# A change to a kernel

A Trainium2 kernel in raw Bass. Each change is traced through the code before it is run; then its result is given, and at the end why.

## The inputs

The reference program's inputs, by name, type and shape:

~~~text
x: float32 [8, 512, 512]
ctx_768: float32 [8, 77, 384]
L0_xattn_Wq: float32 [512, 512]
L0_xattn_Wk: float32 [384, 512]
L0_xattn_Wv: float32 [384, 512]
L0_xattn_Wo: float32 [512, 512]
L0_xattn_bo: float32 [512]
L0_ffn_clip_x: float32 [1]
L0_ffn_clip_down: float32 [1]
L0_ffn_w_gate: float32 [1408, 512]
L0_ffn_w_up: float32 [1408, 512]
L0_ffn_w_down: float32 [512, 1408]
~~~

## The kernel

This version passes the check below.

~~~python
import concourse.bass as bass
from concourse import mybir
from contextlib import ExitStack
class Chain:
    def __init__(self, nc, ctx):
        self.nc, self.ctx = nc, ctx
        self.sems, self.count = {}, {}
        self.queue = {k: [] for k in ("pe", "act", "dve", "pool", "sp")}
        self.seen = {k: {} for k in self.queue}
    def add(self, engine, fn, waits=(), sig=None, by=1):
        need = []
        for tok in waits:
            if tok is None:
                continue
            name, value = tok
            if self.seen[engine].get(name, 0) < value:
                self.seen[engine][name] = value
                need.append((self.sems[name], value))
        sem = None
        if sig is not None:
            if sig not in self.sems:
                self.sems[sig] = self.ctx.enter_context(self.nc.semaphore(sig))
                self.count[sig] = 0
            sem = self.sems[sig]
            self.count[sig] += by
        self.queue[engine].append((need, fn, sem, by))
        return (sig, self.count[sig]) if sig is not None else None
    def dma(self, engine, out, in_, waits, sig):
        f32, f32r = mybir.dt.float32, mybir.dt.float32r
        out, in_ = (v.bitcast(f32) if v.dtype == f32r else v for v in (out, in_))
        return self.add(engine, lambda e: e.dma_start(out, in_), waits, sig, 16)
    def run(self, engine, e):
        for need, fn, sem, by in self.queue[engine]:
            for s, v in need:
                e.wait_ge(s, v)
            ins = fn(e)
            if sem is not None:
                ins.then_inc(sem, by)
class Tokens(dict):
    def get(self, key):
        return None if isinstance(key, int) and key < 0 else self[key]
def block_kernel(nc, x, xT, ctxT, Wq, Wk, Wv, Wo, bo, clip_x, clip_h, w_gate, w_up, w_down, out):
    f32, f32r, bf16 = mybir.dt.float32, mybir.dt.float32r, mybir.dt.bfloat16
    ALU, ACT, AX = mybir.AluOpType, mybir.ActivationFunctionType, mybir.AxisListType
    NB, L, H, D, I = 8, 77, 8, 512, 1408
    NT, NI = 32, 11
    HL = H * L
    MAGIC = 12582912.0
    EPS = 1e-5
    DEPTH = 6
    ctx = ExitStack()
    with ctx:
        c = Chain(nc, ctx)
        add, dma = c.add, c.dma
        def sb(stack, name, shape, dt=f32):
            return stack.enter_context(nc.sbuf_tensor(name, shape, dt))
        def dram(name, shape, dt):
            return nc.dram_tensor(name, shape, dt, kind="Internal").ap()
        kd = dram("k_blocks", (NB, 128, 1232), f32)
        vd = dram("v_halves", (NB * L, 2, D), f32)
        x1d = dram("x1_rows", (NT, 128, D), f32)
        n2d = dram("n2_rows", (NT, 128, D), f32)
        wgud = dram("wgu_ints", (128, 4, 2 * I), bf16)
        wdd = dram("wd_ints", (128, NI, D), bf16)
        hd = dram("h_spill", (2, 128, NI * 512), f32)
        identF = sb(ctx, "identF", [128, 128])
        identB = sb(ctx, "identB", [128, 128], bf16)
        ones = sb(ctx, "ones", [128, 128])
        bob = sb(ctx, "bob", [128, D])
        sdb = sb(ctx, "sdb", [128, D])
        r8 = sb(ctx, "r8", [128, NT])
        va = sb(ctx, "va", [128, NT])
        vb = sb(ctx, "vb", [128, NT])
        r2 = sb(ctx, "r2", [128, NT])
        mr2 = sb(ctx, "mr2", [128, NT])
        mhalf = sb(ctx, "mhalf", [128, 1])
        magic = sb(ctx, "magic", [128, 1])
        amx = sb(ctx, "amx", [128, NT])
        hmx = sb(ctx, "hmx", [128, NB * NI])
        mv1 = sb(ctx, "mv1", [128, NT, 2])
        mv2 = sb(ctx, "mv2", [128, NT, 2])
        bn1 = sb(ctx, "bn1", [128, 2, 6])
        bn2 = sb(ctx, "bn2", [128, 2, 6])
        wmx = sb(ctx, "wmx", [128, 26])
        wsc = sb(ctx, "wsc", [128, 26])
        wiv = sb(ctx, "wiv", [128, 26])
        fsc = sb(ctx, "fsc", [128, 22])
        mx8 = sb(ctx, "mx8", [128, 2, H])
        sm8 = sb(ctx, "sm8", [128, 2, H])
        rs8 = sb(ctx, "rs8", [128, 2, H])
        clips = sb(ctx, "clips", [1, 2])
        sge = sb(ctx, "sge", [1, 2])
        sgp = sb(ctx, "sgp", [1, 2])
        sg = sb(ctx, "sg", [1, 2])
        warm = sb(ctx, "warm", [1, 2])
        gcol = sb(ctx, "gcol", [128, 2])
        gtop = sb(ctx, "gtop", [1, 2])
        gsc = sb(ctx, "gsc", [1, 2, 2])
        g2 = sb(ctx, "g2", [128, 2, 2])
        early = ExitStack()
        wqs = sb(early, "wqs", [128, 2, 4, D], f32r)
        xTr = sb(early, "xTr", [128, 4, 512])
        xTs = sb(early, "xTs", [128, 2, 4, 512], f32r)
        XR = 9
        xn = sb(early, "xn", [128, XR, D])
        wos = sb(early, "wos", [128, 2, 4, D], f32r)
        setup = ExitStack()
        wkr = sb(setup, "wkr", [128, 3, D])
        ctr = sb(setup, "ctr", [128, 3, NB * L])
        wks = sb(setup, "wks", [128, 2, 3, D], f32r)
        wqr = sb(setup, "wqr", [128, 4, D])
        wvr = sb(setup, "wvr", [128, 3, D])
        wor = sb(setup, "wor", [128, 4, D])
        cts = sb(setup, "cts", [128, 2, 3, NB * L], f32r)
        wvs = sb(setup, "wvs", [128, 2, 3, D], f32r)
        vst = sb(setup, "vst", [128, 2, 2, D], f32r)
        kst = sb(setup, "kst", [128, NB, 2, 4, 2 * L], f32r)
        setup.close()
        late = ExitStack()
        UR = 3
        P = sb(late, "P", [128, UR, 640])
        kbd = sb(late, "kbd", [128, 2, 2, 4, 2 * L], f32r)
        qs = sb(late, "qs", [128, 2, 2, 4, 512], f32r)
        RR = 3
        os_ = sb(late, "os", [128, 2, 4, 512], f32r)
        x1 = sb(late, "x1", [128, RR, D])
        n2 = sb(late, "n2", [128, RR, D])
        vbd = sb(late, "vbd", [128, 2, 8, 128], f32r)
        pts = sb(late, "pts", [128, 2, 5, 512], f32r)
        wraw = sb(late, "wraw", [128, 2, I])
        wint = sb(late, "wint", [128, I], bf16)
        wstg = sb(late, "wstg", [128, NI, 128], bf16)
        late.close()
        early.close()
        tail = ExitStack()
        wgu = sb(tail, "wgu", [128, 4 * 2 * I], bf16)
        n2b = sb(tail, "n2b", [128, 2, 4, D])
        qb = sb(tail, "qb", [128, 4, D], bf16)
        nT = sb(tail, "nT", [128, 2, 4, 512], bf16)
        SR = 3
        sil = sb(tail, "sil", [128, SR, 512])
        wd = sb(tail, "wd", [128, NI, D], bf16)
        h = sb(tail, "h", [128, DEPTH, NI, 512])
        tail.close()
        QO = ctx.enter_context(nc.psum_tensor("QO", [128, 1024], f32))
        SP = ctx.enter_context(nc.psum_tensor("SP", [128, 1024], f32))
        PTP = ctx.enter_context(nc.psum_tensor("PTP", [128, 1024], f32))
        WOP = ctx.enter_context(nc.psum_tensor("WOP", [128, 512], f32))
        MI = ctx.enter_context(nc.psum_tensor("MI", [128, 512], f32))
        state = {"use": 0, "lo": []}
        def three(ps, pairs):
            def fn(e):
                n = len(pairs)
                for i, (lh, ll, rh, rl) in enumerate(pairs):
                    e.matmul(ps, lh, rh, start=(i == 0), stop=False)
                    e.matmul(ps, lh, rl, start=False, stop=False)
                    m = e.matmul(ps, ll, rh, start=False, stop=(i == n - 1))
                return m
            return fn
        def qo_product(pairs_of, width, rows, waits, outs, out_waits):
            n = state["use"]
            state["use"] += 1
            bank = QO[0:rows, (n % 2) * 512:(n % 2) * 512 + width]
            free = state["lo"][n - 2] if n >= 2 else None
            t = add("pe", three(bank, pairs_of), [free, *waits], "qo_mm")
            for k, (view, hi, lo) in enumerate(outs(bank)):
                th = add("act", lambda e, a=hi, b=view: e.activation(a, b, ACT.Copy), [t, *out_waits],
                         "qo_hi")
                tl = add("dve", lambda e, a=lo, b=view, h_=hi: e.tensor_tensor(
                    a, b, h_.bitcast(f32), ALU.subtract), [th, *out_waits], "qo_lo")
                last = (th, tl)
            state["lo"].append(last[1])
            return last
        def copy(engine, dst, src, waits, sig):
            if engine == "act":
                return add("act", lambda e: e.activation(dst, src, ACT.Copy), waits, sig)
            return add(engine, lambda e: e.tensor_copy(dst, src), waits, sig)
        def less(engine, dst, a, b, waits, sig):
            return add(engine, lambda e: e.tensor_tensor(dst, a, b.bitcast(f32), ALU.subtract), waits, sig)
        t_wq = dma("sp", wqr[:, :, :], Wq.rearrange("(k p) n -> p k n", p=128), [], "ld_wq")
        t_ctx = dma("sp", ctr[:, :, :], ctxT.rearrange("(k p) n -> p k n", p=128), [], "ld_ctx")
        t_wk = dma("sp", wkr[:, :, :], Wk.rearrange("(k p) n -> p k n", p=128), [], "ld_wk")
        xT_v = xT.rearrange("(k p) n -> p k n", p=128)
        def load_xT(b, waits):
            return dma("sp", xTr[:, :, :], xT_v[:, :, b * 512:(b + 1) * 512], waits, "ld_xT")
        t_xT = {0: load_xT(0, [])}
        t_wv = dma("sp", wvr[:, :, :], Wv.rearrange("(k p) n -> p k n", p=128), [], "ld_wv")
        x_v = x.rearrange("(t p) d -> t p d", p=128)
        t_xn = Tokens()
        def load_xn(n, waits):
            t_xn[n] = dma("sp", xn[:, n % XR, :], x_v[n], waits, f"ld_xn{n % XR}")
        load_xn(0, [])
        t_wo = dma("sp", wor[:, :, :], Wo.rearrange("(k p) n -> p k n", p=128), [], "ld_wo")
        for n in range(1, 4):
            load_xn(n, [])
        t_bo = dma("sp", bob[:, :], bo.partition_broadcast(128), [], "ld_bo")
        dma("act", clips[0:1, 0:1], clip_x.rearrange("(a n) -> a n", a=1), [], "ld_clip")
        t_clip = dma("act", clips[0:1, 1:2], clip_h.rearrange("(a n) -> a n", a=1), [], "ld_clip")
        t_ones = add("pool", lambda e: e.memset(ones[:, :], 1.0), [], "c_one")
        t_kz = add("pool", lambda e: e.memset(kst[:, :, :, :, :].bitcast(f32), 0.0), [], "c_kz")
        t_mh = add("pool", lambda e: e.memset(mhalf[:, :], -0.5), [], "c_mh")
        t_mg = add("pool", lambda e: e.memset(magic[:, :], MAGIC), [], "c_mg")
        t_id = []
        for m in (identF, identB):
            t = add("pool", lambda e, m=m: e.memset(m[:, :], 0.0), [], "c_id")
            t_id.append(add("pool", lambda e, m=m: e.affine_select(
                out=m[:, :], in_=m[:, :], compare_op=ALU.not_equal, fill=1.0, base=0,
                pattern=[[-1, 128]], channel_multiplier=1), [t], "c_id"))
        t_idF, t_idB = t_id
        def colsum(e):
            for k in range(4):
                m = e.matmul(WOP[:, :], ones[:, :], wqr[:, k, :], start=(k == 0), stop=(k == 3))
            return m
        t_cs = add("pe", colsum, [t_ones, t_wq], "wq_sum")
        for k in range(3):
            t = copy("act", cts[:, 0, k, :], ctr[:, k, :], [t_ctx], "sp_hi")
            t_ctxl = less("dve", cts[:, 1, k, :], ctr[:, k, :], cts[:, 0, k, :], [t], "sp_lo")
        for k in range(3):
            t = copy("act", wks[:, 0, k, :], wkr[:, k, :], [t_wk], "sp_hi")
            t_wkl = less("dve", wks[:, 1, k, :], wkr[:, k, :], wks[:, 0, k, :], [t], "sp_lo")
        t_k = {}
        def k_part(half, j):
            s = slice(half * 308, half * 308 + 308)
            w = slice(j * 128, j * 128 + 128)
            b4 = slice(4 * half, 4 * half + 4)
            pairs = [(wks[:, 0, k, w], wks[:, 1, k, w], cts[:, 0, k, s], cts[:, 1, k, s])
                     for k in range(3)]
            last = qo_product(pairs, 308, 128, [t_ctxl, t_wkl], lambda bank: [
                (bank[64 * g:64 * g + 64, :].rearrange("p (b l) -> p b l", b=4),
                 kst[64 * g:64 * g + 64, b4, 0, j, L * g:L * g + L],
                 kst[64 * g:64 * g + 64, b4, 1, j, L * g:L * g + L]) for g in range(2)], [t_kz])
            if j == 3:
                for b0, b1 in ((0, 1), (1, 4)) if half == 0 else ((4, 8),):
                    t = dma("sp", kd[b0:b1].rearrange("b p n -> p b n"),
                            kst[:, b0:b1].rearrange("p b a j n -> p b (a j n)"), list(last), f"st_k{b0}")
                    for b in range(b0, b1):
                        t_k[b] = t
            return last[1]
        t_wql, t_xTs = [], {0: []}
        for m in range(8):
            if m < 4:
                t = add("dve", lambda e, k=m: e.scalar_tensor_tensor(
                    out=wqr[:, k, :], in0=WOP[:, :], scalar=-1.0 / D, in1=wqr[:, k, :],
                    op0=ALU.mult, op1=ALU.add), [t_cs], "wq_c")
            t_kl = k_part(m // 4, m % 4)
            if m < 4:
                t = copy("act", wqs[:, 0, m, :], wqr[:, m, :], [t], "sp_hi")
                t_wql = [less("pool", wqs[:, 1, m, :], wqr[:, m, :], wqs[:, 0, m, :], [t], "wq_lo")]
            elif m < 6:
                for k, eng in ((2 * (m - 4), "dve"), (2 * (m - 4) + 1, "pool")):
                    t = copy("act", xTs[:, 0, k, :], xTr[:, k, :], [t_xT[0]], "xT_hi")
                    t = less(eng, xTs[:, 1, k, :], xTr[:, k, :], xTs[:, 0, k, :], [t], "xT_lo_" + eng)
                    t_xTs[0] = t_xTs[0][-1:] + [t]
        t_c = ("wq_c", 4)
        t_v = Tokens()
        def v_rows(r):
            m = min(128, NB * L - r * 128)
            w = slice(r * 128, r * 128 + m)
            pairs = [(cts[:, 0, k, w], cts[:, 1, k, w], wvs[:, 0, k, :], wvs[:, 1, k, :])
                     for k in range(3)]
            last = qo_product(pairs, 512, m, [t_wvl, t_ctxl], lambda bank: [
                (bank, vst[0:m, r % 2, 0, :], vst[0:m, r % 2, 1, :])], [t_v.get(r - 2)])
            t_v[r] = dma("sp", vd[r * 128:r * 128 + m], vst[0:m, r % 2], list(last), f"st_v{r % 2}")
        t_qh, t_S, t_sub, t_PT, t_PV, t_pl, t_Wo = [Tokens() for _ in range(7)]
        t_kb, t_vb, t_exp, t_norm, t_r8, t_xb, t_x1, t_x1s, t_n2, t_n2s, t_am, t_mv2, t_r2 = [
            Tokens() for _ in range(13)]
        t_bn1, t_qlo, t_oss, t_st2, t_wmx, t_wsc = [Tokens() for _ in range(6)]
        def q_chunk(b, m):
            w = slice(m * 128, m * 128 + 128)
            pairs = [(wqs[:, 0, k, w], wqs[:, 1, k, w], xTs[:, 0, k, :], xTs[:, 1, k, :])
                     for k in range(4)]
            reuse = t_S.get(4 * (b - 2) + 3)
            last = qo_product(pairs, 512, 128, [*t_wql, *t_xTs[b]], lambda bank: [
                (bank, qs[:, b % 2, 0, m, :], qs[:, b % 2, 1, m, :])],
                [reuse, t_wkl, t_ctxl, *t_wql, t_wvl, t_wol])
            t_qlo[b] = last[1]
            t_qh[b, m] = ("qo_mm", c.count["qo_mm"])
        def load_kb(b):
            t_kb[b] = dma("sp", kbd[:, b % 2].rearrange("p a j n -> p (a j n)"), kd[b],
                          [t_k[b], t_S.get(4 * (b - 2) + 3), t_kl], f"ld_kb{b % 2}")
        BLOCKS = [(0, 0), (1, 0), (1, 1), (2, 1), (2, 2), (3, 2), (3, 3), (4, 3)]
        def load_vb(b):
            at = 0
            while at < HL:
                hh, l0, ch, p0 = at // L, at % L, at // 128, at % 128
                n = min(L - l0, 128 - p0)
                blk = BLOCKS.index((ch, hh // 2))
                t = dma("sp", vbd[p0:p0 + n, :, blk, (hh % 2) * 64:(hh % 2) * 64 + 64],
                        vd[b * L + l0:b * L + l0 + n, :, hh * 64:hh * 64 + 64],
                        [t_v[(b * L + L - 1) // 128], t_v[b * L // 128], t_PV.get(b - 1), t_vz], "ld_vb")
                at += n
            t_vb[b] = t
        def S(n):
            b, t = n // 4, n % 4
            w = slice(t * 128, t * 128 + 128)
            def fn(e):
                for j in range(4):
                    o = SP[:, (j // 2) * 512 + (j % 2) * 154:(j // 2) * 512 + (j % 2) * 154 + 154]
                    e.matmul(o, qs[:, b % 2, 0, j, w], kbd[:, b % 2, 0, j, :], start=(j % 2 == 0),
                             stop=False, skip_group_check=True)
                    e.matmul(o, qs[:, b % 2, 0, j, w], kbd[:, b % 2, 1, j, :], start=False,
                             stop=False, skip_group_check=True)
                    m = e.matmul(o, qs[:, b % 2, 1, j, w], kbd[:, b % 2, 0, j, :], start=False,
                                 stop=True, skip_group_check=True)
                return m
            t_S[n] = add("pe", fn, [t_qlo[b], t_kb[b], t_sub.get(n - 1)], "S_mm")
        S4 = SP[:, :].rearrange("p (a c) -> p a c", a=2)[:, :, 0:308].rearrange(
            "p a (h l) -> p a h l", h=4)
        t_mx, t_ag1, t_sum, t_rec = [Tokens() for _ in range(4)]
        def soft_max(n):
            mx = mx8[:, n % 2, :].rearrange("p (a h) -> p a h", a=2)
            t_mx[n] = add("dve", lambda e: e.reduce_max(mx, S4, AX.X), [t_S[n], t_sub.get(n - 2)],
                          "sm_max")
        def soft_sub(n):
            u = P[:, n % UR, 0:HL].rearrange("p (a h l) -> p a h l", a=2, h=4)
            mb = mx8[:, n % 2, :].rearrange("p (a h) -> p a h", a=2).unsqueeze(3).broadcast_to(
                [128, 2, 4, L])
            t_sub[n] = add("dve", lambda e: e.tensor_tensor(u, S4, mb, ALU.subtract),
                           [t_mx[n], t_PT.get(n - UR), t_kl], "sm_sub")
        def soft_exp(n):
            t_exp[n] = add("act", lambda e: e.activation(P[:, n % UR, 0:HL], P[:, n % UR, 0:HL], ACT.Exp,
                                                         scale=r8[:, n:n + 1]),
                           [t_sub[n], t_r8[n]], "sm_exp")
        def soft_sum(n):
            u = P[:, n % UR, 0:HL].rearrange("p (h l) -> p h l", h=H)
            t_sum[n] = add("dve", lambda e: e.reduce_sum(sm8[:, n % 2, :], u, AX.X), [t_exp[n]], "sm_sum")
        def soft_rec(n):
            t_rec[n] = add("dve", lambda e: e.reciprocal(rs8[:, n % 2, :], sm8[:, n % 2, :]),
                           [t_sum[n], t_norm.get(n - 2)], "sm_rec")
        def soft_norm(n):
            u = P[:, n % UR, 0:HL].rearrange("p (h l) -> p h l", h=H)
            rb = rs8[:, n % 2, :].unsqueeze(2).broadcast_to([128, H, L])
            t_norm[n] = add("pool", lambda e: e.tensor_tensor(u, u, rb, ALU.mult), [t_rec[n]], "sm_nrm")
        def PT(n):
            b, t = n // 4, n % 4
            def fn(e):
                for k in range(5):
                    m = e.transpose(PTP[:, k * 128:k * 128 + 128], P[:, n % UR, k * 128:k * 128 + 128],
                                    identF[:, :])
                return m
            t_PT[n] = add("pe", fn, [t_norm[n], t_pl.get(n - 1), t_pz, t_idF], "PT")
        def PT_halves(n):
            b, t = n // 4, n % 4
            src = PTP[:, 0:640].rearrange("p (k c) -> p k c", k=5)
            w = slice(t * 128, t * 128 + 128)
            th = copy("act", pts[:, 0, :, w], src, [t_PT[n], t_PV.get(b - 1), t_v[2], t_k[0], t_k[1], t_k[4]], "PT_hi")
            t_pl[n] = less("dve", pts[:, 1, :, w], src, pts[:, 0, :, w], [th], "PT_lo")
        def PV(b, j):
            pairs = [(vbd[:, 0, i, :], vbd[:, 1, i, :], pts[:, 0, ch, :], pts[:, 1, ch, :])
                     for i, (ch, jj) in enumerate(BLOCKS) if jj == j]
            last = qo_product(pairs, 512, 128, [t_pl[4 * b + 3], t_vb[b]], lambda bank: [
                (bank, os_[:, 0, j, :], os_[:, 1, j, :])], [t_Wo.get(4 * b - 1)] + t_flat)
            t_oss[b, j] = last[1]
            t_PV[b] = ("qo_mm", c.count["qo_mm"])
        def wo_bank(n):
            return {28: SP[:, 0:512], 29: SP[:, 512:1024], 31: PTP[:, 0:512]}.get(n, WOP[:, :])
        def wo(n):
            b, t = n // 4, n % 4
            w = slice(t * 128, t * 128 + 128)
            free = t_x1.get(n - 1) if n < 28 else (t_sub[31], None, t_x1[27], t_pl[31])[n - 28]
            for j in range(4):
                def fn(e, j=j):
                    e.matmul(wo_bank(n), os_[:, 0, j, w], wos[:, 0, j, :], start=(j == 0), stop=False)
                    e.matmul(wo_bank(n), os_[:, 0, j, w], wos[:, 1, j, :], start=False, stop=False)
                    return e.matmul(wo_bank(n), os_[:, 1, j, w], wos[:, 0, j, :], start=False,
                                    stop=(j == 3))
                t_Wo[n] = add("pe", fn, [t_oss[b, j], t_wol, free, t_c], "Wo_mm")
        def first_stats(n):
            t_bn1[n] = add("dve", lambda e: e.bn_stats(out=bn1[:, n % 2, :], in_=xn[:, n % XR, :]),
                           [t_xn[n]], "st1")
        def first_aggr(n):
            t_ag1[n] = add("dve", lambda e: e.bn_aggr(out=mv1[:, n, :], in_=bn1[:, n % 2, :]),
                           [t_bn1[n]], "ag1")
        def first_scale(n):
            t1 = add("pool", lambda e: e.tensor_scalar(va[:, n:n + 1], mv1[:, n, 1:2], EPS, 64.0,
                                                       ALU.add, ALU.mult), [t_ag1[n]], "va")
            t_r8[n] = add("pool", lambda e: e.tensor_tensor(r8[:, n:n + 1], va[:, n:n + 1], mhalf[:, :],
                                                            ALU.pow), [t1, t_mh], "r8")
        def first_bias(n):
            t_xb[n] = add("pool", lambda e: e.tensor_tensor(xn[:, n % XR, :], xn[:, n % XR, :],
                                                            bob[:, :], ALU.add), [t_bn1[n], t_bo], "xb")
        def residual(n):
            k = n % RR
            t_x1[n] = add("dve", lambda e: e.tensor_tensor(x1[:, k, :], wo_bank(n), xn[:, n % XR, :],
                                                           ALU.add),
                          [t_Wo[n], t_xb[n], t_x1s.get(n - RR), t_n2.get(n - RR)] + t_flat, "x1")
            t_x1s[n] = dma("sp", x1d[n], x1[:, k, :], [t_x1[n]], f"st_x1_{k}")
        def second_stats(n):
            t_st2[n] = add("dve", lambda e: e.bn_stats(out=bn2[:, n % 2, :], in_=x1[:, n % RR, :]),
                           [t_x1[n]], "st2")
        def second_aggr(n):
            t_mv2[n] = add("dve", lambda e: e.bn_aggr(out=mv2[:, n, :], in_=bn2[:, n % 2, :]), [t_st2[n]],
                           "ag2")
        def second_scale(n):
            t1 = add("pool", lambda e: e.tensor_scalar(vb[:, n:n + 1], mv2[:, n, 1:2], EPS, 1.0,
                                                       ALU.add, ALU.mult), [t_mv2[n]], "vb")
            t2 = add("pool", lambda e: e.tensor_tensor(r2[:, n:n + 1], vb[:, n:n + 1], mhalf[:, :],
                                                       ALU.pow), [t1, t_mh], "r2")
            t_r2[n] = add("pool", lambda e: e.tensor_scalar(mr2[:, n:n + 1], mv2[:, n, 0:1],
                                                            r2[:, n:n + 1], -1.0, ALU.mult, ALU.mult),
                          [t2], "mr2")
        def normed(n):
            k = n % RR
            t_n2[n] = add("act", lambda e: e.activation(n2[:, k, :], x1[:, k, :], ACT.Identity,
                                                        bias=mr2[:, n:n + 1], scale=r2[:, n:n + 1]),
                          [t_r2[n], t_n2s.get(n - RR), t_am.get(n - RR)], "n2")
            t_n2s[n] = dma("sp", n2d[n], n2[:, k, :], [t_n2[n]], f"st_n2_{k}")
        def largest(n):
            t_am[n] = add("dve", lambda e: e.tensor_reduce(amx[:, n:n + 1], n2[:, n % RR, :], AX.X,
                                                           ALU.max, apply_absolute_value=True),
                          [t_n2[n]], "amx")
        t_xhs = {}
        def split_hi(b, k):
            t_xhs[b, k] = copy("act", xTs[:, 0, k, :], xTr[:, k, :], [t_xT[b], t_qh[b - 1, 3]], "xT_hi")
        def split_lo(b, k):
            t_xTs[b] = [less("pool", xTs[:, 1, k, :], xTr[:, k, :], xTs[:, 0, k, :], [t_xhs[b, k]],
                             "xT_lo_pool")]
        wg_v = w_gate.rearrange("(r p) n -> r p n", p=128)
        wu_v = w_up.rearrange("(r p) n -> r p n", p=128)
        wd_v = w_down.rearrange("(r p) n -> r p n", p=128)
        t_wr, t_wy, t_wb, t_wt, t_we, t_ws, t_wiv = [Tokens() for _ in range(7)]
        t_we["last"] = t_ws["last"] = None
        def w_row(i):
            return (wg_v[i], 4) if i < 11 else (wu_v[i - 11], 4) if i < 22 else (wd_v[i - 22], NI)
        def w_load(i):
            src, n = w_row(i)
            t_wr[i] = dma("sp", wraw[:, i % 2, 0:n * 128], src, [t_wb.get(i - 2), t_k[0], t_k[1], t_k[4]],
                          f"ld_w{i % 2}")
        def w_top(i):
            v = wraw[:, i % 2, 0:w_row(i)[1] * 128]
            t_wmx[i] = add("dve", lambda e: e.tensor_reduce(wmx[:, i:i + 1], v, AX.X, ALU.max,
                                                            apply_absolute_value=True), [t_wr[i]], "w_mx")
        def w_scale(i):
            t_wsc[i] = add("dve", lambda e: e.tensor_scalar_mul(wsc[:, i:i + 1], wmx[:, i:i + 1],
                                                                1.0 / 127.0), [t_wmx[i]], "w_sc")
        def w_inverse(i):
            t_wiv[i] = add("dve", lambda e: e.reciprocal(wiv[:, i:i + 1], wsc[:, i:i + 1]), [t_wsc[i]],
                           "w_iv")
        def w_round(i):
            n = w_row(i)[1]
            v = wraw[:, i % 2, 0:n * 128]
            t_wy[i] = add("act", lambda e: e.activation(v, v, ACT.Identity, bias=magic[:, :],
                                                        scale=wiv[:, i:i + 1]), [t_wiv[i], t_mg], "w_y")
            t_wb[i] = add("pool", lambda e: e.tensor_scalar(wint[:, 0:n * 128], v, -MAGIC, 1.0, ALU.add,
                                                            ALU.mult), [t_wy[i], t_wt.get(i - 1)], "w_int")
        MIb = MI[:, :].bitcast(bf16)
        def w_turn(i, part):
            n = w_row(i)[1]
            k0, k1 = 8 * part, min(n, 8 * part + 8)
            def fn(e):
                for k in range(k0, k1):
                    m = e.transpose(MIb[:, (k - k0) * 128:(k - k0) * 128 + 128],
                                    wint[:, k * 128:k * 128 + 128], identB[:, :])
                return m
            t_wt[i] = add("pe", fn, [t_wb[i], t_idB, t_we.get("last")], "w_tr")
            t_we["last"] = add("act", lambda e: e.activation(
                wstg[:, k0:k1, :], MIb[:, 0:(k1 - k0) * 128].rearrange("p (k c) -> p k c", c=128),
                ACT.Copy), [t_wt[i], t_ws.get("last")], "w_ev")
            if k1 == n:
                dst = (wgud[:, :, i * 128:i * 128 + 128] if i < 22
                       else wdd[:, :, (i - 22) * 128:(i - 21) * 128])
                t_ws["last"] = dma("sp", dst, wstg[:, 0:n, :], [t_we["last"]], "st_w")
        for k in range(3):
            t = copy("act", wvs[:, 0, k, :], wvr[:, k, :], [t_wv], "wv_hi")
            t_wvl = less("dve", wvs[:, 1, k, :], wvr[:, k, :], wvs[:, 0, k, :], [t], "wv_lo")
        first_stats(0)
        first_aggr(0)
        first_scale(0)
        t_woh = copy("act", wos[:, 0], wor[:, :, :], [t_wo], "wo_hi")
        t_wol = None
        for m in range(4):
            q_chunk(0, m)
            if m in (1, 2):
                first_stats(m)
                first_aggr(m)
                first_scale(m)
        t_wol = less("pool", wos[:, 1], wor[:, :, :], wos[:, 0], [t_woh], "wo_lo")
        for n in range(3):
            first_bias(n)
        t_pz = add("pool", lambda e: e.memset(P[:, :, HL:640], 0.0), [t_kl], "c_pz")
        load_kb(0)
        t_xT[1] = load_xT(1, t_xTs[0])
        S(0)
        soft_max(0)
        soft_sub(0)
        soft_exp(0)
        soft_sum(0)
        soft_rec(0)
        v_rows(0)
        soft_norm(0)
        load_kb(1)
        v_rows(1)
        for k in range(4):
            split_hi(1, k)
            split_lo(1, k)
        v_rows(2)
        t_sge = add("act", lambda e: e.activation(sge[:, :], clips[:, :], ACT.Exp, scale=-1.0),
                    [t_clip], "sg_e")
        t_sg = add("dve", lambda e: e.tensor_scalar_add(sgp[:, :], sge[:, :], 1.0), [t_sge], "sg_p")
        t_sg = add("dve", lambda e: e.reciprocal(sg[:, :], sgp[:, :]), [t_sg], "sg")
        def attend(s):
            b, t = s // 4, s % 4
            on = {"s": s + 1 < NT, "x": s + 3 < NT, "wo": s >= 5, "n2": s >= 6, "w": 1 <= s < 27,
                  "turn": 2 <= s < 28, "pv": t == 0 and b >= 1}
            two = s >= 24 and on["turn"]
            def when(key, fn, *args):
                if on[key]:
                    fn(*args)
            def x_in():
                if s + 4 < NT:
                    load_xn(s + 4, [t_x1.get(s + 4 - XR)])
            if s < 26:
                w_load(s)
            if t == 0 and b + 2 < NB:
                t_xT[b + 2] = load_xT(b + 2, t_xTs[b + 1])
            if t == 0:
                when("n2", normed, s - 6)
                when("x", first_stats, s + 3)
                when("w", w_top, s - 1)
                when("x", first_aggr, s + 3)
                when("w", w_scale, s - 1)
                when("x", first_scale, s + 3)
                when("wo", wo, s - 5)
                when("wo", residual, s - 5)
                x_in()
                when("w", w_inverse, s - 1)
                when("wo", second_stats, s - 5)
                when("pv", PV, b - 1, 0)
                when("wo", second_aggr, s - 5)
                when("wo", second_scale, s - 5)
                if two:
                    w_turn(s - 2, 0)
                when("pv", PV, b - 1, 1)
                when("s", S, s + 1)
                when("s", soft_max, s + 1)
                when("s", soft_sub, s + 1)
                when("s", soft_exp, s + 1)
                when("pv", PV, b - 1, 2)
                PT(s)
                when("n2", largest, s - 6)
                when("s", soft_sum, s + 1)
                when("s", soft_rec, s + 1)
                when("pv", PV, b - 1, 3)
                if 1 <= b < NB:
                    load_vb(b)
                if 1 <= b and b + 1 < NB:
                    load_kb(b + 1)
                PT_halves(s)
            else:
                when("n2", normed, s - 6)
                when("s", S, s + 1)
                when("s", soft_max, s + 1)
                when("s", soft_sub, s + 1)
                when("s", soft_exp, s + 1)
                when("n2", largest, s - 6)
                when("w", w_top, s - 1)
                when("s", soft_sum, s + 1)
                when("w", w_scale, s - 1)
                when("s", soft_rec, s + 1)
                when("w", w_inverse, s - 1)
                if two:
                    w_turn(s - 2, 0)
                if b + 1 < NB and t < 3:
                    q_chunk(b + 1, t)
                    if t == 2:
                        q_chunk(b + 1, 3)
                when("wo", wo, s - 5)
                when("wo", residual, s - 5)
                x_in()
                when("x", first_stats, s + 3)
                when("wo", second_stats, s - 5)
                if t == 2 and b + 2 < NB:
                    for k in range(4):
                        split_hi(b + 2, k)
                PT(s)
                PT_halves(s)
                when("x", first_aggr, s + 3)
                when("wo", second_aggr, s - 5)
            if s == 0:
                v_rows(3)
            if s == 1:
                v_rows(4)
            when("s", soft_norm, s + 1)
            if t == 2 and b + 2 < NB:
                split_lo(b + 2, 0)
                split_lo(b + 2, 1)
            if t != 0:
                when("wo", second_scale, s - 5)
                when("x", first_scale, s + 3)
            when("x", first_bias, s + 3)
            if on["turn"]:
                w_turn(s - 2, 1 if two else 0)
            if on["w"]:
                w_round(s - 1)
            if t == 2 and b + 2 < NB:
                split_lo(b + 2, 2)
                split_lo(b + 2, 3)
            if t == 3 and b + 2 < NB:
                q_chunk(b + 2, 0)
            if s == 0:
                q_chunk(1, 0)
        for s in range(32):
            attend(s)
            if s == 1:
                gone = [t_v[4], t_v[3]]
                t_flat = [t_v[4], t_v[3], t_wol, ("qo_mm", c.count["qo_mm"])]
                t_vz = add("pool", lambda e: e.memset(vbd[:, :, :, :].bitcast(f32), 0.0),
                           gone + [t_k[0], t_k[1], t_k[4]], "c_vz")
                load_vb(0)
            if s == 28:
                for r in range(4):
                    dgt = wraw[:, 0, r * 128:r * 128 + 128]
                    t = add("dve", lambda e, r=r, dgt=dgt: e.tensor_scalar_mul(
                        dgt, identF[:, :], wsc[:, 22 + r:23 + r]),
                        [t_idF, t_wsc[25], t_wb[24], t_wb[25]], "dg")
                def spread(e):
                    for r in range(4):
                        m = e.matmul(MI[:, r * 128:r * 128 + 128], ones[:, :],
                                     wraw[:, 0, r * 128:r * 128 + 128], start=True, stop=True)
                    return m
                t = add("pe", spread, [t, t_we["last"]], "sd_mm")
                t_sdb = copy("dve", sdb[:, :], MI[:, :], [t], "sdb")
            if s == 31:
                gone = [t_S[31], *t_xTs[7], ("st_w", c.count["st_w"])]
                t_wgu = dma("sp", wgu[:, :], wgud.rearrange("p k n -> p (k n)"), gone, "ld_wgu")
        wo(27)
        normed(26)
        residual(27)
        second_stats(27)
        largest(26)
        PV(7, 0)
        second_aggr(27)
        second_scale(27)
        PV(7, 1)
        PV(7, 2)
        PV(7, 3)
        for n in range(28, NT):
            wo(n)
            normed(n - 1)
            residual(n)
            second_stats(n)
            if n > 28:
                largest(n - 2)
            second_aggr(n)
            second_scale(n)
        largest(30)
        normed(31)
        largest(31)
        add("act", lambda e: e.activation(warm[:, :], sge[:, :], ACT.Silu), [t_sge], "warm")
        def whole_scale(which, src, waits):
            a = add("dve", lambda e: e.reduce_max(gcol[:, which:which + 1], src, AX.X), waits, "g_col")
            a = add("pe", lambda e: e.transpose(MI[0:1, 0:128], gcol[:, which:which + 1], identF[:, :]),
                    [a, t_sdb], "g_tr")
            a = add("dve", lambda e: e.reduce_max(gtop[:, which:which + 1], MI[0:1, 0:128], AX.X),
                    [a], "g_top")
            a = add("dve", lambda e: e.tensor_scalar(gsc[:, which, 0:1], gtop[:, which:which + 1],
                                                     sg[:, which:which + 1], 1.0 / 127.0, ALU.mult,
                                                     ALU.mult), [a, t_sg], "g_s")
            a = add("dve", lambda e: e.reciprocal(gsc[:, which, 1:2], gsc[:, which, 0:1]), [a], "g_s")
            a = add("pe", lambda e: e.matmul(MI[:, 256:258], ones[0:1, :], gsc[:, which, :],
                                             start=True, stop=True), [a], "g_mm")
            return copy("dve", g2[:, which, :], MI[:, 256:258], [a], "g_out")
        t_nl = {}
        def load_n2(b, waits):
            for tt in range(4):
                t_nl[b, tt] = dma("sp", n2b[:, b % 2, tt, :], n2d[4 * b + tt], waits, f"ld_n2b{b % 2}{tt}")
        for b in range(2):
            load_n2(b, [t_S[31], *t_xTs[7]] + [t_n2s[4 * b + tt] for tt in range(4)])
        t_g1 = whole_scale(0, amx[:, :], [("amx", c.count["amx"])])
        t_fs = add("dve", lambda e: e.tensor_scalar_mul(fsc[:, :], wsc[:, 0:22], g2[:, 0, 0:1]),
                   [t_g1], "fsc")
        flown = [t_x1s[n] for n in range(28, 32)] + [t_n2s[n] for n in range(28, 32)]
        t_wdl = dma("sp", wd[:, :, :], wdd, flown + [t_g1, t_sdb, ("st_w", c.count["st_w"])], "ld_wd")
        PB = PTP[:, :].bitcast(bf16)
        t_q1, t_q2, t_qt, t_nT, t_g, t_u, t_sil, t_h, t_hm = [Tokens() for _ in range(9)]
        t_qd = Tokens()
        def quant(b, tt):
            n = 4 * b + tt
            v = n2b[:, b % 2, tt, :]
            if b == 0 and tt % 2 == 0:
                a = add("dve", lambda e: e.tensor_scalar(v, v, g2[:, 0, 1:2], MAGIC, ALU.mult, ALU.add),
                        [t_nl[b, tt], t_g1], "x_y0")
            else:
                a = add("act", lambda e: e.activation(v, v, ACT.Identity, bias=magic[:, :],
                                                      scale=g2[:, 0, 1:2]), [t_nl[b, tt], t_g1], "x_y")
            a = add("dve", lambda e: e.tensor_scalar(qb[:, tt, :], v, -MAGIC, 127.0, ALU.add, ALU.min),
                    [a, t_qt.get(n - 4)] + flown, "x_q")
            t_q1[n] = a
            t_qd[n] = add("dve", lambda e: e.tensor_scalar_max(qb[:, tt, :], qb[:, tt, :], -128.0),
                          [a], "x_q2")
        def turn(b, tt, engine="act"):
            n = 4 * b + tt
            def fn(e):
                for k in range(4):
                    m = e.transpose(PB[:, (n % 2) * 1024 + k * 128:(n % 2) * 1024 + k * 128 + 128],
                                    qb[:, tt, k * 128:k * 128 + 128], identB[:, :])
                return m
            t_qt[n] = add("pe", fn, [t_qd[n], t_nT.get(n - 2)], "x_tr")
            t_nT[n] = copy(engine, nT[:, b % 2, :, tt * 128:tt * 128 + 128],
                           PB[:, (n % 2) * 1024:(n % 2) * 1024 + 512].rearrange("p (k c) -> p k c", k=4),
                           [t_qt[n], t_u.get((b - 2) * NI + NI - 1)] + flown,
                           "x_T_" + engine)
        def ffn(b, ic):
            n = b * NI + ic
            wv_ = wgu[:, :].rearrange("p (k n) -> p k n", k=4)
            gp = QO[:, (n % 2) * 512:(n % 2) * 512 + 512]
            up = SP[:, (n % 2) * 512:(n % 2) * 512 + 512]
            def prod(ps, col):
                def fn(e):
                    for k in range(4):
                        m = e.matmul(ps, wv_[:, k, col:col + 128], nT[:, b % 2, k, :], start=(k == 0),
                                     stop=(k == 3))
                    return m
                return fn
            t_g[n] = add("pe", prod(gp, ic * 128), [t_nT[4 * b + 2], t_nT[4 * b + 3], t_wgu, t_sil.get(n - 2)], "g_mm1")
            t_u[n] = add("pe", prod(up, I + ic * 128), [t_h.get(n - 2)], "u_mm")
            t_sil[n] = add("act", lambda e: e.activation(sil[:, n % SR, :], gp, ACT.Silu,
                                                         scale=fsc[:, ic:ic + 1]),
                           [t_g[n], t_fs, t_h.get(n - SR)] + flown, "silu")
            hv = h[:, b % DEPTH, ic, :]
            t_h[n] = add("dve", lambda e: e.scalar_tensor_tensor(
                out=hv, in0=up, scalar=fsc[:, 11 + ic:12 + ic], in1=sil[:, n % SR, :], op0=ALU.mult,
                op1=ALU.mult), [t_u[n], t_sil[n], t_sp.get(b - DEPTH)], "h")
            t_hm[n] = add("dve", lambda e: e.tensor_reduce(hmx[:, n:n + 1], hv, AX.X, ALU.max,
                                                           apply_absolute_value=True), [t_h[n]], "hmx")
        t_sp = Tokens()
        for tt in range(4):
            quant(0, tt)
        for tt in range(4):
            turn(0, tt, ("dve", "act")[tt % 2])
        for b in range(NB):
            for ic in range(NI):
                ffn(b, ic)
                if b + 1 < NB and ic in (0, 2, 4, 6):
                    quant(b + 1, ic // 2)
                if b + 1 < NB and ic in (3, 5, 7, 9):
                    turn(b + 1, (ic - 3) // 2)
            if b + 2 < NB:
                load_n2(b + 2, [t_q1[4 * b + 3]] + [t_n2s[4 * (b + 2) + tt] for tt in range(4)])
            if b < 2:
                t_sp[b] = dma("sp", hd[b], h[:, b, :, :].rearrange("p k n -> p (k n)"),
                              [t_h[b * NI + NI - 1]], f"st_h{b}")
        t_g2 = whole_scale(1, hmx[:, :], [("hmx", c.count["hmx"])])
        t_sds = add("dve", lambda e: e.tensor_scalar_mul(sdb[:, :], sdb[:, :], g2[:, 1, 0:1]),
                    [t_g2, t_sdb], "sds")
        hq = wgu[:, :].rearrange("p (r k n) -> p r k n", r=2, k=NI)
        xo = n2b[:, :, :, :].rearrange("p a t n -> p (a t) n")
        out_v = out.rearrange("(t p) d -> t p d", p=128)
        order = [2, 3, 4, 5, 6, 7, 0, 1]
        where = {b: b % DEPTH for b in range(2, 8)}
        where[0], where[1] = 2, 3
        t_back, t_hy, t_hq, t_dn, t_om, t_oa, t_xl1, t_os = [Tokens() for _ in range(8)]
        def load_x1(m):
            n = 4 * order[m // 4] + m % 4
            t_xl1[m] = dma("sp", xo[:, m % 4, :], x1d[n],
                           [t_oa.get(m - 4), t_x1s[n], t_q1[31]], f"ld_x1b{m % 4}")
        for m in range(4):
            load_x1(m)
        parts_of, done = {}, {}
        def quant_h(i, p):
            b = order[i]
            k0, k1 = parts_of[i][p]
            hv = h[:, where[b], k0:k1, :]
            qv = hq[:, i % 2, k0:k1, :]
            a = add("act", lambda e: e.activation(hv, hv, ACT.Identity, bias=magic[:, :],
                                                  scale=g2[:, 1, 1:2]),
                    [t_g2] + ([t_back[b]] if b < 2 else []), "h_y")
            a = add("dve", lambda e: e.tensor_scalar(qv, hv, -MAGIC, 127.0, ALU.add, ALU.min),
                    [a, t_dn.get(4 * (i - 2) + 3)], "h_q")
            done[i, p] = add("dve", lambda e: e.tensor_scalar_max(qv, qv, -128.0), [a], "h_q2")
            if p == len(parts_of[i]) - 1 and i in (0, 1):
                t_back[i] = dma("sp", h[:, where[i], :, :].rearrange("p k n -> p (k n)"), hd[i],
                                [a, t_sp[i]], f"ld_h{i}")
        def down(i, tt):
            m = 4 * i + tt
            n = 4 * order[i] + tt
            ps = (QO, SP)[(m % 4) // 2][:, (m % 2) * 512:(m % 2) * 512 + 512]
            for p, (k0, k1) in enumerate(parts_of[i]):
                def fn(e, k0=k0, k1=k1):
                    for k in range(k0, k1):
                        mm = e.matmul(ps, hq[:, i % 2, k, tt * 128:tt * 128 + 128], wd[:, k, :],
                                      start=(k == 0), stop=(k == NI - 1))
                    return mm
                t_dn[m] = add("pe", fn, [done[i, p], t_wdl, t_om.get(m - 4)], "dn_mm")
            so = 4 + m % 4
            t_om[m] = add("dve", lambda e: e.tensor_tensor(xo[:, so, :], ps, sdb[:, :], ALU.mult),
                          [t_dn[m], t_sds, t_os.get(m - 4), t_q1[31]], "o_m")
            t_oa[m] = add("pool", lambda e: e.tensor_tensor(xo[:, so, :], xo[:, so, :], xo[:, m % 4, :],
                                                            ALU.add), [t_om[m], t_xl1[m]], "o_a")
            t_os[m] = dma("sp", out_v[n], xo[:, so, :], [t_oa[m]], f"st_o{m % 4}")
            if m + 4 < NT:
                load_x1(m + 4)
        for i in range(NB):
            parts_of[i] = [(0, 1), (1, 3), (3, 5), (5, 8), (8, 11)] if i == 0 else [(0, 3), (3, 6), (6, 9),
                                                                                  (9, 11)]
        for p in range(5):
            quant_h(0, p)
        for i in range(NB):
            for tt in range(4):
                if i + 1 < NB:
                    quant_h(i + 1, tt)
                down(i, tt)
        every = [(k, v) for k, v in c.count.items() if k.startswith("st_")]
        c.add("sp", lambda e: None, every)
        block = ctx.enter_context(nc.Block())
        @block.sync
        def _(e):
            c.run("sp", e)
        @block.gpsimd
        def _(e):
            c.run("pool", e)
        @block.scalar
        def _(e):
            c.run("act", e)
        @block.vector
        def _(e):
            c.run("dve", e)
        @block.tensor
        def _(e):
            c.run("pe", e)
def kernel(**inputs):
    import numpy as np
    import concourse.bacc as bacc
    from concourse import mybir as mb
    from concourse.bass_utils import run_bass_kernel_spmd as launch
    x = np.ascontiguousarray(inputs["x"]).reshape(4096, 512)
    ctx = np.ascontiguousarray(inputs["ctx_768"]).reshape(616, 384)
    arrays = {
        "in_x": x,
        "in_xT": np.ascontiguousarray(x.T),
        "in_ctxT": np.ascontiguousarray(ctx.T),
    }
    for name in ("xattn_Wq", "xattn_Wk", "xattn_Wv", "xattn_Wo", "xattn_bo", "ffn_clip_x", "ffn_clip_down",
                 "ffn_w_gate", "ffn_w_up", "ffn_w_down"):
        arrays["in_" + name] = np.ascontiguousarray(inputs["L0_" + name])
    nc = bacc.Bacc("TRN2", target_bir_lowering=False, num_devices=1)
    args = [nc.dram_tensor(k, a.shape, mb.dt.from_np(a.dtype), kind="ExternalInput").ap()
            for k, a in arrays.items()]
    args.append(nc.dram_tensor("out_0", (4096, 512), mb.dt.float32, kind="ExternalOutput").ap())
    block_kernel(nc, *args)
    r = launch(nc, [arrays], core_ids=[0])
    return r.results[0]["out_0"].reshape(8, 512, 512)
~~~

## The check

Each version is built for the chip and then run in the instruction-level simulator with its race detector on. The run must end, and the outputs must be finite and agree with the reference within bounds. A version can fail by a data race, a semaphore race, a deadlock, NaN or inf, wrong values, a read of memory that it has not written, or a refusal by the build. The simulator fills memory that was never written with NaN and refuses most reads of bytes that still belong to an earlier tile.

## Change 1, to the kernel above

~~~diff
--- before.py
+++ after.py
@@ -444,22 +444,22 @@
             t_wb[i] = add("pool", lambda e: e.tensor_scalar(wint[:, 0:n * 128], v, -MAGIC, 1.0, ALU.add,
                                                             ALU.mult), [t_wy[i], t_wt.get(i - 1)], "w_int")
         MIb = MI[:, :].bitcast(bf16)
-        def w_turn(i, part):
+        PTb = PTP[:, :].bitcast(bf16)
+        def w_turn(i):
             n = w_row(i)[1]
-            k0, k1 = 8 * part, min(n, 8 * part + 8)
+            dst = [(MIb if k < 8 else PTb)[:, (k if k < 8 else k + 2) * 128:][:, 0:128] for k in range(n)]
             def fn(e):
-                for k in range(k0, k1):
-                    m = e.transpose(MIb[:, (k - k0) * 128:(k - k0) * 128 + 128],
-                                    wint[:, k * 128:k * 128 + 128], identB[:, :])
+                for k in range(n):
+                    m = e.transpose(dst[k], wint[:, k * 128:k * 128 + 128], identB[:, :])
                 return m
             t_wt[i] = add("pe", fn, [t_wb[i], t_idB, t_we.get("last")], "w_tr")
-            t_we["last"] = add("act", lambda e: e.activation(
-                wstg[:, k0:k1, :], MIb[:, 0:(k1 - k0) * 128].rearrange("p (k c) -> p k c", c=128),
-                ACT.Copy), [t_wt[i], t_ws.get("last")], "w_ev")
-            if k1 == n:
-                dst = (wgud[:, :, i * 128:i * 128 + 128] if i < 22
-                       else wdd[:, :, (i - 22) * 128:(i - 21) * 128])
-                t_ws["last"] = dma("sp", dst, wstg[:, 0:n, :], [t_we["last"]], "st_w")
+            for src, k0, k1 in ((MIb[:, 0:1024], 0, min(n, 8)), (PTb[:, 1280:1664], 8, n)):
+                if k0 < k1:
+                    t_we["last"] = add("act", lambda e, src=src, k0=k0, k1=k1: e.activation(
+                        wstg[:, k0:k1, :], src[:, 0:(k1 - k0) * 128].rearrange("p (k c) -> p k c", c=128),
+                        ACT.Copy), [t_wt[i], t_ws.get("last")], "w_ev")
+            out_ = wgud[:, :, i * 128:i * 128 + 128] if i < 22 else wdd[:, :, (i - 22) * 128:(i - 21) * 128]
+            t_ws["last"] = dma("sp", out_, wstg[:, 0:n, :], [t_we["last"]], "st_w")
         for k in range(3):
             t = copy("act", wvs[:, 0, k, :], wvr[:, k, :], [t_wv], "wv_hi")
             t_wvl = less("dve", wvs[:, 1, k, :], wvr[:, k, :], wvs[:, 0, k, :], [t], "wv_lo")
@@ -500,9 +500,8 @@
         t_sg = add("dve", lambda e: e.reciprocal(sg[:, :], sgp[:, :]), [t_sg], "sg")
         def attend(s):
             b, t = s // 4, s % 4
-            on = {"s": s + 1 < NT, "x": s + 3 < NT, "wo": s >= 5, "n2": s >= 6, "w": 1 <= s < 27,
+            on = {"s": s + 1 < NT, "x": s + 3 < NT, "wo": s >= 5, "n2": s >= 6, "am": s >= 7, "w": 1 <= s < 27,
                   "turn": 2 <= s < 28, "pv": t == 0 and b >= 1}
-            two = s >= 24 and on["turn"]
             def when(key, fn, *args):
                 if on[key]:
                     fn(*args)
@@ -514,7 +513,6 @@
             if t == 0 and b + 2 < NB:
                 t_xT[b + 2] = load_xT(b + 2, t_xTs[b + 1])
             if t == 0:
-                when("n2", normed, s - 6)
                 when("x", first_stats, s + 3)
                 when("w", w_top, s - 1)
                 when("x", first_aggr, s + 3)
@@ -528,8 +526,6 @@
                 when("pv", PV, b - 1, 0)
                 when("wo", second_aggr, s - 5)
                 when("wo", second_scale, s - 5)
-                if two:
-                    w_turn(s - 2, 0)
                 when("pv", PV, b - 1, 1)
                 when("s", S, s + 1)
                 when("s", soft_max, s + 1)
@@ -537,7 +533,7 @@
                 when("s", soft_exp, s + 1)
                 when("pv", PV, b - 1, 2)
                 PT(s)
-                when("n2", largest, s - 6)
+                when("am", largest, s - 7)
                 when("s", soft_sum, s + 1)
                 when("s", soft_rec, s + 1)
                 when("pv", PV, b - 1, 3)
@@ -547,19 +543,16 @@
                     load_kb(b + 1)
                 PT_halves(s)
             else:
-                when("n2", normed, s - 6)
                 when("s", S, s + 1)
                 when("s", soft_max, s + 1)
                 when("s", soft_sub, s + 1)
                 when("s", soft_exp, s + 1)
-                when("n2", largest, s - 6)
+                when("am", largest, s - 7)
                 when("w", w_top, s - 1)
                 when("s", soft_sum, s + 1)
                 when("w", w_scale, s - 1)
                 when("s", soft_rec, s + 1)
                 when("w", w_inverse, s - 1)
-                if two:
-                    w_turn(s - 2, 0)
                 if b + 1 < NB and t < 3:
                     q_chunk(b + 1, t)
                     if t == 2:
@@ -576,25 +569,30 @@
                 PT_halves(s)
                 when("x", first_aggr, s + 3)
                 when("wo", second_aggr, s - 5)
+            when("n2", normed, s - 6)
             if s == 0:
                 v_rows(3)
             if s == 1:
                 v_rows(4)
             when("s", soft_norm, s + 1)
-            if t == 2 and b + 2 < NB:
+            more = t == 2 and b + 2 < NB
+            if on["turn"]:
+                w_turn(s - 2)
+            if more:
                 split_lo(b + 2, 0)
                 split_lo(b + 2, 1)
-            if t != 0:
+            else:
+                if t != 0:
+                    when("wo", second_scale, s - 5)
+                    when("x", first_scale, s + 3)
+                when("x", first_bias, s + 3)
+            when("w", w_round, s - 1)
+            if more:
+                split_lo(b + 2, 2)
+                split_lo(b + 2, 3)
                 when("wo", second_scale, s - 5)
                 when("x", first_scale, s + 3)
-            when("x", first_bias, s + 3)
-            if on["turn"]:
-                w_turn(s - 2, 1 if two else 0)
-            if on["w"]:
-                w_round(s - 1)
-            if t == 2 and b + 2 < NB:
-                split_lo(b + 2, 2)
-                split_lo(b + 2, 3)
+                when("x", first_bias, s + 3)
             if t == 3 and b + 2 < NB:
                 q_chunk(b + 2, 0)
             if s == 0:
@@ -627,6 +625,7 @@
         normed(26)
         residual(27)
         second_stats(27)
+        largest(25)
         largest(26)
         PV(7, 0)
         second_aggr(27)
~~~

### Trace

1. The diff, hunk by hunk.
- Hunk 1: `w_turn(i, part)` becomes `w_turn(i)`. A new view `PTb` (bf16 over PSUM tensor `PTP`) takes chunks k = 8..10, and `MIb` keeps k = 0..7. One PE item on `w_tr`, one or two ScalarE copies on `w_ev`, one DMA on `st_w`.
- Hunk 2: new key `"am": s >= 7`; `two` is removed.
- Hunks 3 to 6: the early `normed(s - 6)` and the early `w_turn(s - 2, 0)` leave both branches; `largest(s - 6)` becomes `largest(s - 7)`. The `normed` and `largest` calls touch `n2`, `x1`, `amx` and the semaphores `n2`, `amx`, among others.
- Hunk 7: `normed(s - 6)` follows the branches. `w_turn` moves ahead of the Pool work. For `more` steps, `second_scale`, `first_scale` and `first_bias` follow the four `split_lo` calls.
- Hunk 8: `largest(25)` is added to the tail.

2. Token lookups at build time. Does any `Tokens` lookup meet a missing key? `largest(n)` needs `t_n2[n]`. At s = 7, `largest(0)` finds `t_n2[0]` from s = 6; at s = 31, `largest(24)` finds `t_n2[24]` from s = 30. `normed(s - 6)` needs `t_r2[s - 6]`, made by `second_scale` in step s - 1, and `t_am.get(s - 9)`, made in step s - 2. `residual(s - 5)` needs `t_n2.get(s - 8)`, also from step s - 2. In the tail, `normed(26)` needs `t_am[23]` (s = 30), `normed(27)` needs `t_am[24]` (s = 31), and `normed(28)` needs `t_am[25]`, which the added `largest(25)` supplies. Every key exists before its use.

3. Coverage of `amx`. The loop writes columns 0..24. The tail writes 25, 26, then 27, 28, 29 inside `for n in range(28, NT)`, then 30 and 31. That makes 32 columns, and `whole_scale(0, ...)` waits on the final `amx` count. No column is read unwritten.

4. Ring slots `n2` and `x1` (RR = 3). `normed(n)` overwrites `n2[:, n % 3]` after `t_n2s.get(n - RR)` and `t_am.get(n - RR)`. For n = 3, slot 0 is released by the store of row 0 and by `largest(0)`. `residual(n)` overwrites `x1` after `t_x1s.get(n - RR)` and `t_n2.get(n - RR)`. These waits name tokens, so they travel with the moved calls and both rings stay guarded.

5. Pool reordering. `more` holds at s = 2, 6, ..., 22. There `first_scale(s + 3)` feeds `soft_exp(s + 3)` two steps later through `t_r8`, `first_bias(s + 3)` feeds `residual` through `t_xb`, and `second_scale(s - 5)` feeds `normed` one step later through `t_r2`. Each of the three is called once per step in either branch. `w_round(s - 1)` waits on `t_wt.get(i - 1)` = `t_wt[s - 2]`, and `w_turn(s - 2)` is still added before it. Every token in a wait comes from an item added earlier, so no cycle can form.

6. Addresses and legality of the new operand. For k = 8, 9, 10, `dst[k]` is `PTb` columns 1280:1408, 1408:1536, 1536:1664, which is bytes 2560..3327 of each partition. The copy reads `PTb[:, 1280:1664]`, 384 elements, three chunks, all written by the same `fn` and guarded by `t_wt[i]`. Each output has unit step, even length and a 4-byte-aligned start; the Trainium skill, page "PSUM — Partial Sum Buffer", gives this as the form in which a 2-byte PE transpose lands correctly. `MIb` chunks 0..7 fill 1024 bf16, one bank. Both copies wait on `t_ws.get("last")` before writing `wstg`, and the store waits on the later `w_ev` value. The operand is legal and the data path is whole.

7. Who else uses that bank? `PTP` is `[128, 1024]` f32, two banks: bytes 0..2047 and 2048..4095. `PT(n)` writes `PTP[:, k * 128:k * 128 + 128]` for k = 0..4, so chunk 4 is columns 512:640, bytes 2048..2559, in the second bank. `PT_halves` reads `src = PTP[:, 0:640]`, first on ScalarE (`PT_hi`), then on VectorE (`PT_lo`). The new region at 2560..3327 is disjoint in bytes but lies in the same bank on all 128 partitions. The same PSUM page states that two different engines on one bank and quadrant collide even at disjoint columns, reads against reads included, and that guarding must go by bank and quadrant rather than address.

8. The `PTb` path runs for n = 11, that is i = 22..25, at s = 24..27. Is the PE write of `w_turn(22)` ordered against the readers in `PT_halves(24)`? The PE queue at s = 24 ends `PT(24)`, `PV(5, 3)`, `w_turn(22)`.
- `w_turn(22)` waits on `[t_wb[22], t_idB, t_we["last"]]`. `t_wb[22]` and the `w_ev` copy of i = 21 were both added in step 23, before `PT(24)`.
- `PV(5, 3)` waits on the `qo_lo` of `PV(5, 1)`, `t_pl[23]`, `t_vb[5]` and `qo_product`'s `free`; all of these were added before `PT_halves(24)`.
- `PT_hi(24)` waits on `t_PT[24]` and older tokens; `PT_lo(24)` waits on `PT_hi(24)`. Neither waits on `w_tr`.
No PE wait reaches `t_pl[24]` until `PT(25)`, which comes after `w_turn(22)`. The transposes into bytes 2560..3327 are therefore unordered against both the ScalarE read and the VectorE read of that bank.

9. The ScalarE copy out of `PTb`. It waits on `t_wt[22]` and `t_ws["last"]` only. Its ScalarE predecessor is `normed(18)`, which waits on `t_r2[18]`, `t_n2s[15]` and `t_am[15]`, all from earlier steps. Nothing places it after `PT_lo(24)` on VectorE, which gives a second unordered pair in the bank: ScalarE read against VectorE read.

10. The next writer. `PT(25)` waits on `t_norm[25]`, `t_pl[24]`, `t_pz`, `t_idF`. `soft_norm(25)` is added before `w_turn(22)`. On PE at s = 25, `S(26)` waits on `t_sub[25]`, `q_chunk(7, 1)` on the `qo_lo` of `PV(5, 2)`, and `wo(20)` on `t_x1[19]`, all from step 24 ahead of the copy. So the PE write of chunk 4 is not ordered after the `w_ev` read of the same bank, a third pair.

11. Middle and last trips. At s = 25, 26, 27, `w_turn` follows `PT(s)` on PE directly, since `t` is not 0 and the `v_rows` calls are long past, while `PT_halves(s)` starts on completion of `PT(s)`. The overlap is at its tightest there. The old code kept all eleven chunks in `MI`, with each part waiting on `t_we["last"]`; that guard still covers `MI` and `PTb` against the previous copy, and names nothing of `PT_hi` or `PT_lo`.

12. Remaining places. `spread` at s = 28 waits on `t_we["last"]`, now the second copy of i = 25, so `MI` stays guarded. `st_w` still counts 26 stores. A 2-byte transpose clears the bank's written-bits, but no accumulating matmul is open in `PTP` during s = 24..27, so the values in columns 512:640 are not altered by it.

13. Weighing. The build should accept the operands (step 6), tokens and waits close (steps 2 to 5), and no unwritten bytes are read. The one fault is the shared second bank of `PTP`, unordered on every schedule from s = 24 on, met first as the transposes of `w_turn(22)` against `PT_hi(24)` or `PT_lo(24)`. Since the bytes are disjoint, a pass is possible only if the detector judges by address alone. The forecast is a data race in the form of a PSUM bank conflict.

Verdict before the run: it fails with a data race (chance of passing: 14 in 100).

### Result

The version failed with a data race.

~~~text
PsumBankConflict: PSUM bank conflict (core 0): Activation READ(PTP) and the earlier PE WRITE(PTP) both use PSUM bank 5, partitions 0-31, and nothing orders them: the earlier instruction is PE instruction #1389 and engine Activation is only synchronized with PE instructions through #1378.
Prior Instruction I-6192 :  PE Matmult out=[dt.bfloat16@PTP_set+1536:[[2048, 128], [1, 128]]] in=[dt.bfloat16@identB_set:[[128, 128], [1, 128]], dt.bfloat16@wint_set+1280:[[1408, 128], [1, 128]]] start_tensor_calc=True stop_tensor_calc=True is_transpose=True tile_size=(128, 128) tile_position=(0, 0)  update:S[w_tr]++1
Current Instruction I-1910 : ACT Activation wait:S[PT]>=25 out=[dt.float32r@pts_set:[[5120, 128], [512, 5], [1, 128]]] in=[dt.float32@PTP_set:[[1024, 128], [1, 640]], 0, 1, 0] func=ActivationFunctionType.Copy  update:S[PT_hi]++1
~~~

## Trying a fix

Step 8 found it: `PT_hi(24)`, `S[PT]>=25`, meets `w_turn(22)`'s eleventh transpose (1536 = 12·128), PE #1389, in bank 5; Activation knows PE only through #1378, `PV(5, 3)`. Steps 9 and 10 name the other pairs; both directions need waits, since all eight PSUM banks are taken.

~~~diff
--- before.py
+++ after.py
@@ -339,5 +339,5 @@
                                     identF[:, :])
                 return m
-            t_PT[n] = add("pe", fn, [t_norm[n], t_pl.get(n - 1), t_pz, t_idF], "PT")
+            t_PT[n] = add("pe", fn, [t_norm[n], t_pl.get(n - 1), t_pz, t_idF, t_we.get("last")], "PT")
         def PT_halves(n):
             b, t = n // 4, n % 4
@@ -453,5 +453,6 @@
                     m = e.transpose(dst[k], wint[:, k * 128:k * 128 + 128], identB[:, :])
                 return m
-            t_wt[i] = add("pe", fn, [t_wb[i], t_idB, t_we.get("last")], "w_tr")
+            t_wt[i] = add("pe", fn, [t_wb[i], t_idB, t_we.get("last"),
+                                     t_pl[i + 2] if n > 8 else None], "w_tr")
             for src, k0, k1 in ((MIb[:, 0:1024], 0, min(n, 8)), (PTb[:, 1280:1664], 8, n)):
                 if k0 < k1:
~~~

For i = 22..25 the transposes now follow `PT_lo(i + 2)`, hence `PT_hi(i + 2)`, and the `w_ev` copies follow them. The next `PT` follows the later copy, so every pair in bank 5 is ordered. `t_pl[i + 2]` exists because `PT_halves(s)` precedes `w_turn(s - 2)`, and at the first `PT` the `"last"` entry is None. Both waits point backward, so no deadlock arises. The remaining risk is a fault elsewhere in the reordered steps. Chance of passing: 90 in 100.

The patched version passed the check.

The run confirms that the two waits remove the conflict and that no second fault showed; the patched version was not run on a chip. The change stands. More order than needed comes with it: `PT(3)` to `PT(24)` also wait on copies out of `MI` alone, and chunks 0..7 of each 11-chunk row wait for `PT_lo`. The overlap of those transposes with `PT_halves` is given up. Neither wait was tested alone.

## Why change 1 failed

The rule comes from the Trainium skill, page "PSUM — Partial Sum Buffer": two engines on one bank and quadrant collide even at disjoint columns. A chip is exposed too: by that page, accesses that overlap in time raise error status 1004, and most of the colliding reads return wrong data (not run). Before the change the transposes wrote `MI` alone, in parts of at most eight chunks, and each part's wait on `t_we.get("last")` ordered it after the ScalarE copy, the bank's only other user up to step 27.

The trace in hindsight. The forecast was right. Steps 7 and 8 decided it. Step 8's "`PV(5, 3)` waits on the `qo_lo` of `PV(5, 1)`... and `qo_product`'s `free`" counts one wait twice; `free` is that token. Step 8's "`PT_hi(24)` waits on `t_PT[24]` and older tokens" is also inexact: `t_PV.get(b - 1)` is the token of `PV(5, 3)`, which follows `PT(24)` on PE. It still precedes `w_turn(22)`, so it orders nothing against the transposes. Step 9's "Its ScalarE predecessor is `normed(18)`" skips the `MIb` copy of the same `w_turn`, which is queued between them with the same waits; the conclusion stands. The result settles step 13's doubt: the detector judges by bank. The second and third pairs (steps 9, 10) were not reported; the patched version orders the second through the transposes' wait on `t_pl[i + 2]` and the third through the wait of `PT` on `t_we.get("last")`.

To carry over. When a change parks data in spare columns of a PSUM tensor, work out the 2 KiB bank of the new bytes and list every engine that touches that bank in the same 32-partition quadrants. Each cross-engine pair on one bank and quadrant needs an order through semaphores, direct or by way of other instructions, even where the bytes are disjoint.
